# A change to a kernel

A Trainium2 kernel in raw Bass. Each change is traced through the code before it is run; then its result is given, and at the end why.

## The inputs

From the reference program:

~~~python
kernel_name = 'mk_recurrent_d1_jaxref_r4_6749d9'
~~~

The reference program's inputs, by name, type and shape:

~~~text
L0_attn_x: float32 [8, 512, 512]
L0_attn_Wq: float32 [512, 512]
L0_attn_bq: float32 [512]
L0_attn_Wk: float32 [512, 512]
L0_attn_bk: float32 [512]
L0_attn_Wv: float32 [512, 512]
L0_attn_bv: float32 [512]
L0_attn_Wo: float32 [512, 512]
L0_attn_bo: float32 [512]
L0_ffn_SU_ug: float32 [512]
L0_ffn_SU_dp: float32 [2048]
L0_ffn_Wscale_ug: float32 [4096]
L0_ffn_Wscale_dp: float32 [512]
L0_ffn_W_up: float32 [2048, 512]
L0_ffn_W_gate: float32 [2048, 512]
L0_ffn_W_down: float32 [512, 2048]
~~~

## The kernel

This version passes the check below. Parts that the changes do not touch are left out, as marked.

~~~python
from contextlib import ExitStack
import concourse.bass as bass
from concourse import mybir
F32 = mybir.dt.float32
F16 = mybir.dt.float16
BF16 = mybir.dt.bfloat16
I32 = mybir.dt.int32
ALU = mybir.AluOpType
ACT = mybir.ActivationFunctionType
AX_X = mybir.AxisListType.X
REDUCE_MAX = bass.bass_isa.ReduceOp.max
P = 128
CHUNKS, T, D = 8, 512, 512
F = 2048
HEAD_DIM = D // 16
KB = D // P
TB = T // P
NI = F // P
EPS = 1e-5
PAIRS = CHUNKS // 2
FP = NI // 2
QKV_GROUPS = 6
GROUPS = QKV_GROUPS + 2 * FP
PIECES = GROUPS + 2
LOADS = PIECES + 2 * KB
RING, LATER_RING = (1, 2, 3, 4, 0), (1, 2, 3, 4)
X_SCALE = 256.0
# ... lines 28 to 39 left out
HI, LO = 0, 1
B11, B21, B22, T1, T2, T3, T4 = range(7)
# ... lines 42 to 44 left out
P1, P6, P7, P4, P5, P3, P2 = range(7)
# ... lines 46 to 54 left out
C11, C22, C21, C12 = range(4)
GATE_ORDER = [(d, j) for j in (C11, C22, C21, C12) for d in range(2)]
OUT_ORDER = [(d, j) for d in range(2) for j in (C11, C22, C21, C12)]
# ... lines 58 to 63 left out
SEVEN_FROM, SEVEN = 2, 6
REST = FP - SEVEN
REST_BANKS = (6, 7)
R11, R21, R22, R12 = range(7, 11)
DOWN_SLOTS = (P1, P2, P6, P7, P5, R11, P4, P3)
DOWN_ORDER = [(d, m) for ms in ((P1, P2), (P6,), (P7,), (P5,), (R11,), (R21,), (R22,), (R12,), (P4,), (P3,))
              for d in range(2) for m in ms]
# ... lines 71 to 76 stand in the diff
FOLD_DOWN_AT, TAKE_DOWN_AT = (8, 10, 12, 13), (9, 11, 13, 14)
DOWN_HIGH_AT, DOWN_LOW_AT = 14, 15
# ... lines 79 to 86 left out
for _i in range(1, FP):
# ... lines 88 to 113 left out
ORDER = [at for g in range(PIECES) for at in group_order(g)]
def products_to(p, g, m):
    return len(ORDER) * (p - 1) + ORDER.index((g, m)) + 1
# ... lines 117 to 130 left out
ALL_LOADS = [(p, n) for p in range(1, PAIRS) for n in range(LOADS)]
def loads_into(p, n):
    to = ALL_LOADS.index((p, n)) + 1
# ... lines 134 to 148 left out
def build(nc, x, x_t, wk_t, wv_t, wq_t, wo_t, ug_t, down_t, vecs, ident_in, hada_in, signs_in, out):
# ... lines 150 to 158 stand in the diff
        def sem(name):
            return ctx_stack.enter_context(nc.semaphore(name))
        h_all = sb("h_all", [P, FP * 2048])
        raw_ug = h_all[:, :].rearrange("p (i m k n) -> p i m k n", i=FP, m=2, k=KB)
        h_late = h_all[:, 2048 * (FP - 2):].bitcast(F16)
        h = h_all[:, :].bitcast(F16).rearrange("p (i t s n) -> p i t s n", i=FP, t=4, s=2)
        ring = sb("ring", [P, 5, 4096], F16)
        xops = sb("xops", [P, 2, 2, 7, 512], F16)
        work = sb("work", [P, 15, 512])
        x_ln, t_sums = work[:, 0:8, :], work[:, 8:12, :]
        spread = work[:, 8:12, :].rearrange("p (m c) n -> p m c n", m=2)
        ctx = sb("ctx", [P, 9, 512])
# ... lines 171 to 226 left out
        bv_in = sb("bv_in", [P, KB])
        s_ugw, i_ugw = sb("s_ugw", [P, 4]), sb("i_ugw", [P, 4])
        s_ug, s_w, i_ug, i_w = s_ugw[:, 0:2], s_ugw[:, 2:4], i_ugw[:, 0:2], i_ugw[:, 2:4]
        su_out = sb("su_out", [P, 2, KB])
        su2, bound = sb("su2", [P, 1]), sb("bound", [P, NI])
        s_h, i_h = sb("s_h", [P, NI]), sb("i_h", [P, NI])
        gate_out, up_out = sb("gate_out", [P, NI]), sb("up_out", [P, NI])
        coef_down = sb("coef_down", [P, NI])
        coef_e = sb("coef_e", [P, NI])
        s_d, i_d, d_out = sb("s_d", [P, 1]), sb("i_d", [P, 1]), sb("d_out", [P, KB])
        stats = sb("stats", [P, 2 * TB, 6])
# ... lines 238 to 244 stand in the diff
        bank = [ctx_stack.enter_context(nc.psum_tensor(f"bank{i}", [P, 512], F32)) for i in range(8)]
# ... lines 246 to 249 left out
        mean_root_made, mean_root_stored, spread_loaded = sem("mean_root_made"), sem("mean_root_stored"), sem("spread_loaded")
        attn_raw_loaded = [sem(f"attn_raw_loaded{m}") for m in range(4)]
        ug_loaded = [sem(f"ug_loaded{i}") for i in range(FP)]
# ... lines 253 to 260 left out
        df_stored = sem("df_stored")
        unit_loaded = [sem(f"unit_loaded{u}") for u in range(2)]
# ... lines 263 to 287 left out
        plain_done, product_done = sem("plain_done"), sem("product_done")
# ... lines 289 to 293 left out
        unit_summed, unit_hi, unit_made = sem("unit_summed"), sem("unit_hi"), sem("unit_made")
# ... lines 295 to 297 left out
        quad_done, down_done, o_done = sem("quad_done"), sem("down_done"), sem("o_done")
# ... lines 299 to 328 left out
        def rest_weight(slot, half, e, i, s):
            at = 2048 * half + 256 * (REST * e + i - SEVEN) + 128 * s
            return ring[:, slot, at:at + 128]
        def unit_part(u, a):
# ... lines 333 to 339 stand in the diff
            return unit_sums(u)[:, o // 2, 256 * (o % 2):256 * (o % 2) + 256].rearrange("p (k n) -> p k n", k=2)
        def unit_out(u):
            return unit_part(u, 2).rearrange("p c (m s n) -> p c m s n", m=4, s=2)
        def raw_down(e):
            return ring[:, 3 + e % 2, :].bitcast(F32).rearrange("p (k n) -> p k n", k=NI)
        def free_tokens(b0, b1, dt):
            return xops[:, :, :, b0:b1, :].rearrange("p a s b n -> p (a s) (b n)").bitcast(dt)
        fly_down = free_tokens(T3, T4 + 1, F32).rearrange("p r (k n) -> p r k n", k=KB)
# ... lines 348 to 391 left out
        def wait_taken(eng, p, g, j):
            kind = kind_of(g)
# ... lines 394 to 401 left out
        def wait_free(eng, p, g, j):
# ... lines 403 to 405 left out
            if g >= GROUPS and p >= SEVEN_FROM:
                eng.wait_ge(seven_done, down_to(p, 1, P3))
# ... lines 408 to 417 left out
            kind = kind_of(g - 3)
# ... lines 419 to 427 left out
        def tile_in(eng, p, g, j):
# ... lines 429 to 431 left out
            if j == C21:
                eng.wait_ge(product_done, products_to(p, g, P4))
# ... lines 434 to 437 left out
        def _(sp):
# ... lines 439 to 460 left out
            def load_first_quad(n):
# ... lines 462 to 464 left out
                elif n >= 2:
                    sp.wait_ge(quad_done, n - 1)
                src = scr_d[QUADS[n % KB], :, :, :].rearrange("p e n -> p (e n)")
                sp.dma_start(ring[:, 3 + n % 2, :], src).then_inc(slot_loaded[3 + n % 2], 16)
            def wait_used(p, n):
                if n < GROUPS:
                    sp.wait_ge(product_done, products_to(p, n, P3))
# ... lines 472 to 474 left out
                elif p >= SEVEN_FROM:
                    sp.wait_ge(product_done, products_to(p, n - 2 * KB, P3))
                elif n < GROUPS + KB:
                    sp.wait_ge(quad_done, 2 * KB * p + n - GROUPS + 1)
                elif n < PIECES + KB:
                    sp.wait_ge(product_done, products_to(p, n - KB, P3))
                else:
                    sp.wait_ge(quad_done, 2 * KB * p + n - PIECES + 1)
            def load_seven(p, n):
                slot, m = slot_of(p, n), DOWN_SLOTS[n - GROUPS]
                if p == SEVEN_FROM:
                    for u in range(2):
                        sp.wait_ge(unit_stored[u], 16 * UNITS)
                if m == R11:
                    to = ring[:, slot, :].rearrange("p (c e n) -> p c e n", c=2, e=KB)
# ... lines 490 to 493 left out
                to = ring[:, slot, 0:512 * SEVEN].rearrange("p (d n) -> p d n", d=2)
                a = FACTORS[m][0]
                if a < A11:
                    for d in range(2):
                        sp.dma_start(to[:, d, :], scr_s[a, :, d, :]).then_inc(slot_loaded[slot], 16)
                    return
                r, half = ((0, 0), (0, 1), (1, 1))[a - A11]
                sp.dma_start(to[:, :, 0:1024], scr_d[2 * half, :, 2 * r:2 * r + 2, :]).then_inc(slot_loaded[slot], 16)
                sp.dma_start(to[:, :, 1024:256 * SEVEN], scr_d[2 * half + 1, :, 2 * r:2 * r + 2, 0:1024 - 256 * REST]) \
                    .then_inc(slot_loaded[slot], 16)
            def load(p, n):
# ... lines 505 to 508 left out
                elif slot in (3, 4):
                    sp.wait_ge(quad_done, 7 + slot - 3)
# ... lines 511 to 531 left out
                sp.dma_start(ring[:, slot, :], src).then_inc(slot_loaded[slot], 16)
            def load_x(p):
# ... lines 534 to 546 stand in the diff
                        sp.wait_ge(out_stored[t], 16 * c)
                        if c >= 2 and c % 2 == 0:
                            sp.wait_ge(product_done, products_to(c // 2, PIECES - 1, P3))
# ... lines 550 to 555 left out
                    sp.dma_start(out[c, t * P:(t + 1) * P, :], x_res[:, t, :]).then_inc(out_stored[t], 16)
            def load_pair_res(p):
# ... lines 558 to 565 stand in the diff
            for c in FIRST_CHUNKS:
                for t in range(TB):
                    sp.dma_start(x_ln[:, TB * c + t, :], x[c, t * P:(t + 1) * P, :]) \
# ... lines 569 to 583 left out
            for n in range(GROUPS):
# ... lines 585 to 597 left out
                if n == GROUPS - 3:
                    sp.wait_ge(flown, FP)
# ... lines 600 to 607 left out
                         ring[:, 0, :].rearrange("p (g n) -> p g n", g=2)).then_inc(o_stored, 16)
            load_res(0)
# ... lines 610 to 615 stand in the diff
            load_first_quad(2 * KB - 1)
            for p in range(1, PAIRS):
                for n in range(LOADS):
                    load(p, n)
                    if n == (len(RING) if p < SEVEN_FROM else len(LATER_RING)) - 1:
# ... lines 621 to 628 stand in the diff
                    load_res(2 * p)
                    store(2 * p)
# ... lines 631 to 637 stand in the diff
        def _(pool):
            pool.memset(minus_half[:, :], -0.5).then_inc(halves_set, 1)
            pool.wait_ge(halves_set, 1)
            def rstd_of(p):
                pool.wait_ge(var_ready, p)
                pool.tensor_tensor(rstd[:, :], var_eps[:, :], minus_half[:, :], ALU.pow).then_inc(rstd_ready, 1)
            def all_max(a, b):
                return pool.partition_all_reduce(amax_all[:, a:b], amax[:, a:b], P, REDUCE_MAX)
            def load_stats(p, c):
                if c:
                    pool.wait_ge(stats_taken, 2 * p - 1)
                elif p == 1:
                    pool.wait_ge(piece_made, GROUPS)
                    for s in range(4):
                        pool.wait_ge(stage_stored[s], 16 * FP)
# ... lines 653 to 658 left out
                pool.partition_all_reduce(ctx_max_all[:, :], ctx_max[:, 8:9], P, REDUCE_MAX) \
                    .then_inc(ctx_max_all_ready, 1)
# ... lines 661 to 678 stand in the diff
                to = scr_s[:, :, d, 512 * q:512 * q + 512].rearrange("o p n -> p o n")
                for a in range(2):
                    pool.dma_start(to[:, 2 * a:2 * a + 2, :],
                                   unit_part(u, 2)[:, a, :].rearrange("p (o n) -> p o n", o=2)).then_inc(unit_stored[u % 2], 16)
            def load_blocks(n):
                if n == S_RING:
                    pool.wait_ge(quad_done, 2 * KB)
# ... lines 686 to 725 left out
            for p in range(1, PAIRS):
                if 1 < p < PAIRS - 1:
                    load_stats(p + 1, 0)
                    load_stats(p + 1, 1)
                if p < PAIRS - 1:
# ... lines 731 to 742 stand in the diff
                act.wait_ge(attn_raw_loaded[m], 16)
# ... lines 744 to 747 left out
            def normalise_second(t):
                act.wait_ge(shift_made, 1)
                at = x_ln[:, TB * FIRST_CHUNKS[1] + t, :]
                act.activation(at, at, ACT.Identity, bias=shift[:, t:t + 1],
                               scale=rstd[:, TB * FIRST_CHUNKS[1] + t:TB * FIRST_CHUNKS[1] + t + 1]) \
                    .then_inc(xn_second_ready, 1)
            def first_x_high(a):
# ... lines 755 to 757 left out
                act.activation(xops[:, kk, HI, b, :], src[:, :], ACT.Copy).then_inc(x_hi, 1)
# ... lines 759 to 776 stand in the diff
                    act.wait_ge(plain_done, 4 * n - 8)
# ... lines 778 to 790 left out
            def ug_high(n, second):
                q, k0 = 2 * (n - QKV_GROUPS) + second, 0 if second else 2
                act.wait_ge(fold_done, q + 1)
                if q < 4:
                    act.wait_ge(normed, FP)
# ... lines 796 to 850 left out
            def down_high(e):
                for a in range(2):
                    act.wait_ge(d_scaled, 4 * e + 2 * a + 2)
                    if not a:
# ... lines 855 to 862 stand in the diff
                act.wait_ge(piece_stored[0], 16 * 8)
# ... lines 864 to 882 left out
            def unit_high(u):
                act.wait_ge(unit_summed, u + 1)
                if u >= 2:
# ... lines 886 to 891 stand in the diff
                wait_free(act, p, g, j)
                if g >= GROUPS:
                    take_o(p, g, j).then_inc(copied, 1)
                else:
                    act.activation(tile(g, j), chain_bank(g)[:, :], ACT.Copy).then_inc(copied, 1)
# ... lines 897 to 922 left out
            def hidden_high(p, g, j):
                i = (g - QKV_GROUPS) // 2
                act.wait_ge(h_made, 32 * p + 4 * i + j + 1)
                if p:
                    act.wait_ge(quad_done, 2 * KB * min(p, SEVEN_FROM))
# ... lines 928 to 931 left out
                if p == SEVEN_FROM:
                    for u in range(2):
                        act.wait_ge(unit_stored[u], 16 * UNITS)
# ... lines 935 to 938 left out
            def hidden_sums_high(p, i):
                g = QKV_GROUPS + 2 * i + 1
                act.wait_ge(hidden_summed, sums_of_hidden(p, i))
                act.activation(h[:, i, TILE_OF[C12], HI, :], tile(g, C12), ACT.Copy).then_inc(h_hi, 1)
# ... lines 943 to 948 left out
            def take(p, g, j):
                kind = kind_of(g)
# ... lines 951 to 958 left out
                elif kind == IS_O and j == C21:
                    act.wait_ge(product_done, products_to(p, g, P4))
# ... lines 961 to 988 left out
            def group(p, g):
# ... lines 990 to 996 left out
                if g and kind_of(g - 1) == IS_UP:
                    take(p, g - 1, C22)
                if g:
                    take(p, g - 1, C21)
                copy_sum(p, g, 2)
                if g + 1 < GROUPS:
                    copy_sum(p, g + 1, 0)
# ... lines 1004 to 1006 left out
                        load_late(late_sums(g - 1) + 1)
# ... lines 1008 to 1015 stand in the diff
                act.activation(down_tile(d, j), chain_bank(d)[:, :], ACT.Copy).then_inc(seven_copied, 1)
            def seven_gate(p, d, j):
# ... lines 1018 to 1021 left out
                else:
                    act.wait_ge(seven_summed, down_summed_to(p, d, {C11: "11", C22: "22", C12: "12"}[j]))
                    src = down_tile(d, j)
                act.activation(down_tile(d, j), src, ACT.Silu, scale=d_out[:, t:t + 1]).then_inc(gate_ready, 1)
            def seven_and_o(p):
# ... lines 1027 to 1034 left out
                if p < PAIRS - 1:
                    x_high(p + 1, 0)
                    t_high(p + 1, 0)
                    x_high(p + 1, 1)
                    t_high(p + 1, 1)
                for d, j in GATE_ORDER:
                    seven_gate(p, d, j)
# ... lines 1042 to 1053 stand in the diff
                    if t < TB - 1:
                        act.wait_ge(down_done, 3 * c + t + 1)
                    else:
                        act.wait_ge(quad_done, KB * c + KB)
# ... lines 1058 to 1061 left out
            def take_out(c):
                act.wait_ge(out_scaled, 1)
                for t in range(TB):
# ... lines 1065 to 1067 left out
                    elif t == 0:
                        for s in range(4):
                            act.wait_ge(stage_stored[s], 16 * FP)
# ... lines 1071 to 1104 left out
            for p in range(1, PAIRS):
                for g in range(GROUPS):
                    group(p, g)
                for j in (C22, C21, C12):
                    take(p, GROUPS - 1, j)
                if p >= SEVEN_FROM:
                    seven_and_o(p)
                    continue
# ... lines 1113 to 1127 stand in the diff
            class Chain:
                def __init__(self, counter):
                    self.counter, self.n = counter, 0
                def after(self, ins):
                    self.n += 1
                    ins.then_inc(self.counter, 1)
                    dve.wait_ge(self.counter, self.n)
# ... lines 1135 to 1180 left out
            def first_inverse_root():
# ... lines 1182 to 1185 left out
                for _ in range(NEWTON_STEPS):
                    prep.after(dve.scalar_tensor_tensor(newton[:, :], rstd[:, :], -0.5, rstd[:, :], ALU.mult, ALU.mult))
                    prep.after(dve.tensor_tensor(newton[:, :], newton[:, :], var_eps[:, :], ALU.mult))
                    prep.after(dve.scalar_tensor_tensor(rstd[:, :], newton[:, :], 1.5, rstd[:, :], ALU.add, ALU.mult))
            def scale_root():
                prep.after(dve.tensor_scalar(rstd[:, :], rstd[:, :], X_SCALE, None, ALU.mult))
            def second_shift():
                at = slice(TB * FIRST_CHUNKS[1], TB * FIRST_CHUNKS[1] + TB)
                dve.scalar_tensor_tensor(shift[:, :], mean_var[:, at, 0], -1.0, rstd[:, at], ALU.mult, ALU.mult) \
                    .then_inc(shift_made, 1)
            def normalise(t):
                dve.tensor_scalar(x_ln[:, t, :], x_ln[:, t, :], mean_var[:, t, 0:1], rstd[:, t:t + 1],
                                  ALU.subtract, ALU.mult).then_inc(xn_ready, 1)
# ... lines 1199 to 1208 stand in the diff
                    dve.wait_ge(x_t_loaded[c], 16 * p)
                    at = x_ln[:, KB * c:KB * c + KB, :]
                    mean, root = (spread[:, m, c, :].unsqueeze(1).to_broadcast([P, KB, T]) for m in range(2))
                    prep.after(dve.tensor_tensor(at, at, mean, ALU.subtract))
                    dve.tensor_tensor(at, at, root, ALU.mult).then_inc(x_made, 1)
            def first_x_high(a):
                kk, b = FIRST_BLOCKS[a]
                dve.wait_ge(xp_done, a + 1)
                dve.tensor_scalar(xops[:, kk, HI, b, :], bank[X_BANKS[kk, b]][:, :], 1.0, None, ALU.mult) \
                    .then_inc(x_mid_hi, 1)
            def first_x_low(a):
# ... lines 1220 to 1225 left out
                last = dve.tensor_tensor(xops[:, kk, LO, b, :], src[:, :], xops[:, kk, HI, b, :], ALU.subtract)
                if a % 4 == 1:
                    last.then_inc(x_half, 1)
# ... lines 1229 to 1235 stand in the diff
                else:
                    dve.wait_ge(x_made, 2 * p)
                prep.after(dve.tensor_tensor(t_sums[:, 0, :], b12, b11, ALU.subtract))
# ... lines 1239 to 1248 stand in the diff
                dve.wait_ge(x_hi, len(HIGH_BY_ACT) + 3 * n + 3)
                for a in range(2):
                    b = T1 + 2 * a
                    last = dve.tensor_tensor(xops[:, kk, LO, b:b + 2, :], t_sums[:, 2 * a:2 * a + 2, :],
                                             xops[:, kk, HI, b:b + 2, :], ALU.subtract)
                last.then_inc(x_ready, 1)
            def add(p, g, j):
                at, m = ((right_bank(g), P2), (left_bank(g), P5), None, (left_bank(g), P3))[j]
                dve.wait_ge(product_done, products_to(p, g, m))
                dve.wait_ge(copied, 3 * nth(p, g) + (1, 3, 0, 2)[j])
                if g >= GROUPS:
                    dve.scalar_tensor_tensor(o_tile(p, g, j), at[:, :], o_out[:, 0:1], o_tile(p, g, j),
                                             ALU.mult, ALU.add) \
                        .then_inc(summed, 1)
                else:
                    dve.tensor_tensor(tile(g, j), at[:, :], tile(g, j), ALU.add).then_inc(summed, 1)
# ... lines 1265 to 1282 left out
            def context(p, g, j):
# ... lines 1284 to 1286 left out
                elif p > SEVEN_FROM:
                    dve.wait_ge(product_done, products_to(p - 1, PIECES - 1, P3))
# ... lines 1289 to 1302 left out
            def hidden_low(p, g, j):
# ... lines 1304 to 1308 left out
                dve.tensor_tensor(at[:, LO, :], tile(g, j), at[:, HI, :], ALU.subtract).then_inc(h_ready, 1)
            def hidden_sums(p, i, part):
                g = QKV_GROUPS + 2 * i + 1
                b11, b22, b21, b12 = (tile(g, j) for j in (C11, C22, C21, C12))
# ... lines 1313 to 1316 left out
                else:
                    dve.tensor_tensor(b11, b22, b11, ALU.subtract)
                    dve.tensor_tensor(b21, b21, b22, ALU.subtract).then_inc(hidden_summed, 1)
            def hidden_sums_low(p, i):
# ... lines 1321 to 1323 left out
                dve.tensor_tensor(at[:, LO, :], tile(g, C12), at[:, HI, :], ALU.subtract).then_inc(h_ready, 1)
# ... lines 1325 to 1328 left out
            def use(p, g, j):
                kind = kind_of(g)
# ... lines 1331 to 1350 left out
            def split_ctx(p, n):
# ... lines 1352 to 1358 left out
                dve.scalar_tensor_tensor(at[:, LO, :], ctx_f(n), s_c[:, 0:1], at[:, HI, :],
                                         ALU.mult, ALU.subtract).then_inc(ctx_split, 1)
            def ctx_sums(p, kk):
                b11, b12, b21, b22 = (ctx_f(4 * kk + n) for n in range(KB))
# ... lines 1363 to 1372 left out
                dve.tensor_tensor(s4, b21, s2, ALU.subtract).then_inc(ct_made, 1)
# ... lines 1374 to 1392 left out
            def weight_scale(m):
# ... lines 1394 to 1400 left out
                dve.sem_inc(attn_scaled, 1)
            def attn_low(n):
# ... lines 1403 to 1405 left out
                dve.scalar_tensor_tensor(at[:, LO, :, :, :], attn_rows(raw_attn[m], n // 3), s_attn[:, m:m + 1],
                                         at[:, HI, :, :, :], ALU.mult, ALU.subtract).then_inc(piece_made, 1)
# ... lines 1408 to 1414 left out
            def s_sums(n):
                src = s_raw(n)
                to = s_sum(n)
                a11, a12, a21, a22 = (src[:, k:k + 2, r, :] for r in range(2) for k in (0, 2))
# ... lines 1419 to 1431 left out
                dve.tensor_tensor(to[:, S4, :, :], a12, to[:, S2, :, :], ALU.subtract).then_inc(s_summed, 1)
            def s_low(n):
                src, to = s_sum(n).rearrange("p o k n -> p (o k n)"), s_out(n)
# ... lines 1435 to 1442 left out
            def read_norms():
                dve.wait_ge(normed, FP)
# ... lines 1445 to 1462 left out
            def scale_hidden():
# ... lines 1464 to 1477 left out
                dve.sem_inc(coef_ready, 1)
# ... lines 1479 to 1499 left out
            def fold_low(i, m):
                dve.wait_ge(flown_hi, 2 * i + m + 1)
                dve.scalar_tensor_tensor(flown_low(i, m).rearrange("p (r n) -> p r n", r=2),
                                         raw_ug[:, i, m, :, :].rearrange("p (r k) n -> p r (k n)", r=2),
                                         s_w[:, m:m + 1], flown_high[:, 2 * m:2 * m + 2, :],
                                         ALU.mult, ALU.subtract).then_inc(flown_split, 1)
            def fly_down_level(e, level):
                raw, mid = raw_down(e).rearrange("p (r k) n -> p r k n", r=KB), fly_down
                src, dst = (mid, raw) if level % 2 else (raw, mid)
                if level == 0:
                    dve.wait_ge(d_squared, KB)
# ... lines 1511 to 1517 stand in the diff
                    low, high = (src[:, :, lows, :], src[:, :, highs, :])
# ... lines 1519 to 1522 left out
                dve.tensor_tensor(to_low, low, high, ALU.add)
                last = dve.tensor_tensor(to_high, low, high, ALU.subtract)
# ... lines 1525 to 1560 left out
            def o_scale():
# ... lines 1562 to 1565 left out
                dve.sem_inc(o_scaled, 1)
# ... lines 1567 to 1575 left out
            def gated(c, t):
# ... lines 1577 to 1597 left out
                dve.tensor_tensor(res_of(c, t), res_of(c, t), gate_of(c, t), ALU.add).then_inc(out_ready, 1)
            def pair_outputs(p, ns):
                for n in ns:
                    d, j = OUT_ORDER[n]
                    gated(2 * p + CHUNK_OF[j], d + 2 * ROW_OF[j])
            def seven_add(p, d, a):
                m, j, at = {"22a": (P5, C22, left_bank(d)), "11": (R11, C11, right_bank(d)),
                            "22": (R22, C22, bank[REST_BANKS[d]]), "12": (P3, C12, left_bank(d))}[a]
                dve.wait_ge(seven_done, down_to(p, d, m))
                dve.wait_ge(seven_copied, down_copied_to(p, d, {C11: P1, C12: P6, C22: P7}[j]))
                if a == "22":
# ... lines 1609 to 1616 stand in the diff
                dve.tensor_tensor(unit_sum(u, S3), a11, a21, ALU.subtract)
                prep.after(dve.tensor_tensor(unit_sum(u, S2), unit_sum(u, S1), a11, ALU.subtract))
                dve.tensor_tensor(unit_sum(u, S4), a12, unit_sum(u, S2), ALU.subtract).then_inc(unit_summed, 1)
            def unit_low(u):
                dve.wait_ge(unit_hi, u + 1)
                to = unit_out(u)
                dve.tensor_tensor(to[:, :, :, LO, :], unit_sums(u).rearrange("p c (m n) -> p c m n", m=4),
                                  to[:, :, :, HI, :], ALU.subtract).then_inc(unit_made, 1)
# ... lines 1625 to 1663 left out
            def group(p, g):
# ... lines 1665 to 1671 left out
                add(p, g, C11)
                if g >= 2 and in_seven(p, g - 2):
                    hidden_sums_low(p, (g - 2 - QKV_GROUPS) // 2)
                if g:
                    use(p, g - 1, C12)
# ... lines 1677 to 1679 left out
                add(p, g, C22)
                if g and in_seven(p, g - 1):
                    hidden_sums(p, i, 1)
# ... lines 1683 to 1695 stand in the diff
                    s_sums(late_sums(g))
                if p < PAIRS - 1:
# ... lines 1698 to 1702 left out
            def seven_and_o(p):
                if p < PAIRS - 1:
                    x_sums(p + 1, 0)
                    t_low(p + 1, 0)
# ... lines 1707 to 1716 left out
                add(p, GROUPS + 1, C11)
                add(p, GROUPS + 1, C22)
                pair_outputs(p, (2, 3))
                add(p, GROUPS + 1, C12)
            def last_sums(p):
                g = GROUPS - 1
                use(p, g, C22)
                hidden_low(p, g, C11)
                use(p, g, C21)
                hidden_low(p, g, C22)
                add(p, g, C12)
# ... lines 1728 to 1733 stand in the diff
            scale_root()
# ... lines 1735 to 1779 left out
            t_low(1, 1)
            s_low(S_EARLY + 4)
            outputs(1)
            for p in range(1, PAIRS):
# ... lines 1784 to 1787 left out
                if p < PAIRS - 1:
                    normalise_pair(p + 1)
# ... lines 1790 to 1810 stand in the diff
        def _(pe):
            def plain_tile(g, j):
                at, r, c = first_piece(g), ROW_OF[j], CHUNK_OF[j]
                terms = [(kk, dh, s, xs) for kk in range(2) for dh in range(2) for s, xs in ((HI, HI), (HI, LO), (LO, HI))]
                for n, (kk, dh, s, xs) in enumerate(terms):
                    mm = pe.matmul(plain_bank(g, j)[:, :], at[:, s, 2 * dh + kk, r, :],
                                   xops[:, kk, xs, PLAIN_B[dh][c], :],
# ... lines 1818 to 1910 left out
            def product(p, g, m):
# ... lines 1912 to 1921 left out
                to = chain_bank(g) if m in (P1, P6, P7, P4) else right_bank(g) if m == P2 else left_bank(g)
# ... lines 1923 to 1929 left out
                mm.then_inc(product_done, 1)
# ... lines 1931 to 1964 left out
            def seven(p, d, m):
# ... lines 1966 to 1980 left out
                to = chain_bank(d) if m in (P1, P6, P7, P4) else right_bank(d) if m == P2 else left_bank(d)
# ... lines 1982 to 1992 left out
            def rest(p, d, m):
# ... lines 1994 to 1996 left out
                if m == R11:
                    pe.wait_ge(slot_loaded[slot], 16 * loads_into(p, n))
                    pe.wait_ge(h_ready, 32 * p + 4 * FP)
# ... lines 2000 to 2007 left out
                to = {R11: right_bank(d), R21: chain_bank(d), R22: bank[REST_BANKS[d]], R12: left_bank(d)}[m]
# ... lines 2009 to 2078 left out
            def down_part(c, a, ts):
# ... lines 2080 to 2102 left out
                elif ts[-1] == TB - 1:
                    mm.then_inc(quad_done, 1)
# ... lines 2105 to 2107 left out
            def out_product(c, t):
                if c == 0 and t == 0:
# ... lines 2110 to 2112 left out
                    pe.wait_ge(stage_made, 4 * FP)
# ... lines 2114 to 2186 left out
~~~

## The check

Each version is built for the chip and then run in the instruction-level simulator with its race detector on. The run must end, and the outputs must be finite and agree with the reference within bounds. A version can fail by a data race, a semaphore race, a deadlock, NaN or inf, wrong values, a read of memory that it has not written, or a refusal by the build. The simulator fills memory that was never written with NaN and refuses most reads of bytes that still belong to an earlier tile.

## Change 1, to the kernel above

~~~diff
--- before.py
+++ after.py
@@ -71,6 +71,7 @@
 DOWN_COPIES = ((0, P1), (1, P1), (0, P6), (1, P6), (0, P7), (1, P7))
 DOWN_SUMS = [(d, a) for a in ("22a", "11", "22", "12") for d in range(2)]
 UNITS = SEVEN
+LATE_OUTS = {0: (4,), 1: (5,), 4: (6, 7)}
 PROBE, SQUARE_DOWN_AT = (2, 3, 0, 1), (15, 16, 19, 20)
 DOWN_FROM, DOWN_EVERY = 20, 16
 FLY_DOWN_AT, SCALE_DOWN_AT = (1, 2, 3, 4), 4
@@ -150,9 +151,9 @@
     scr_g = nc.dram_tensor("scr_g", (PIECES, P, 4096), F16, kind="Internal").ap()
     scr_f = nc.dram_tensor("scr_f", (2 * FP, P, 1024), F32, kind="Internal").ap()
     scr_d = nc.dram_tensor("scr_d", (KB, P, KB, 1024), F16, kind="Internal").ap()
-    scr_df = nc.dram_tensor("scr_df", (KB, P, 2048), F32, kind="Internal").ap()
+    scr_u = nc.dram_tensor("scr_u", (FP, P, 2, 2, 256), F32, kind="Internal").ap()
     scr_s = nc.dram_tensor("scr_s", (4, P, 2, 256 * SEVEN), F16, kind="Internal").ap()
-    scr_m = nc.dram_tensor("scr_m", (2, 2 * TB, P), F32, kind="Internal").ap()
+    scr_m = nc.dram_tensor("scr_m", (4 * TB, P), F32, kind="Internal").ap()
     with ExitStack() as ctx_stack:
         def sb(name, shape, dt=F32):
             return ctx_stack.enter_context(nc.sbuf_tensor(name, shape, dt))
@@ -238,7 +239,7 @@
         mean_var = sb("mean_var", [P, 2 * TB, 2])
         var_eps, rstd = sb("var_eps", [P, 2 * TB]), sb("rstd", [P, 2 * TB])
         newton, shift = sb("newton", [P, 2 * TB]), sb("shift", [P, TB])
-        mean_root = sb("mean_root", [P, 2, 2 * TB])
+        mean_root, mean_root_t = sb("mean_root", [P, 32]), sb("mean_root_t", [P, 32])
         ctx_max, ctx_max_all = sb("ctx_max", [P, 9]), sb("ctx_max_all", [P, 1])
         s_c, i_c = sb("s_c", [P, 1]), sb("i_c", [P, 1])
         o_in, o_out = sb("o_in", [P, 1]), sb("o_out", [P, 1])
@@ -333,7 +334,7 @@
             i0, at = ((0, 2), (2, 2), (4, 2), (6, 2), (4, 0), (6, 0))[3 * (u % 2) + a]
             return h[:, i0:i0 + 2, at, :, :].rearrange("p c s n -> p c (s n)")
         def unit_raw(u):
-            return unit_part(u, 0).bitcast(F32).rearrange("p c (k r n) -> p c k r n", k=2, r=2)
+            return unit_part(u, 0).bitcast(F32).rearrange("p r (h k n) -> p r h k n", h=2, k=2)
         def unit_sums(u):
             return unit_part(u, 1).bitcast(F32)
         def unit_sum(u, o):
@@ -534,13 +535,15 @@
                 sp.wait_ge(h_ready, 32 * p)
                 for c in range(2):
                     sp.dma_start(x_ln[:, KB * c:KB * c + KB, :], x_t[2 * p + c, :, :, :]).then_inc(x_t_loaded[c], 16)
+            def store_stats(p):
+                sp.wait_ge(mean_root_made, p)
+                for b in range(KB):
+                    sp.dma_start(scr_m[:, 32 * b:32 * b + 32], mean_root_t[32 * b:32 * b + 4 * TB, :]) \
+                        .then_inc(mean_root_stored, 16)
             def spread_stats(p):
-                sp.wait_ge(mean_root_made, p)
-                sp.dma_start(scr_m.rearrange("m t p -> p m t"), mean_root[:, :, :], allow_slow_non_contiguous=True) \
-                    .then_inc(mean_root_stored, 16)
-                sp.wait_ge(mean_root_stored, 16 * p)
+                sp.wait_ge(mean_root_stored, 64 * p)
                 sp.dma_start(spread.rearrange("p m c n -> p (m c n)"),
-                             scr_m.rearrange("m t p -> (m t p)").partition_broadcast(P)).then_inc(spread_loaded, 16)
+                             scr_m.rearrange("t p -> (t p)").partition_broadcast(P)).then_inc(spread_loaded, 16)
             def load_res(c):
                 for t in range(TB):
                     if c:
@@ -558,8 +561,9 @@
                 for c in range(2):
                     for t in range(TB):
                         sp.dma_start(res_of(2 * p + c, t), x_t[2 * p + c, :, t, :]).then_inc(res_loaded[c], 16)
-            def store_pair(p):
-                for n, (d, j) in enumerate(OUT_ORDER):
+            def store_pair(p, ns):
+                for n in ns:
+                    d, j = OUT_ORDER[n]
                     c, t = 2 * p + CHUNK_OF[j], d + 2 * ROW_OF[j]
                     sp.wait_ge(out_ready, 8 * p + n + 1)
                     sp.dma_start(out[c, t * P:(t + 1) * P, :], res_of(c, t)).then_inc(out_stored[t], 16)
@@ -610,6 +614,8 @@
             for n in range(KB, 2 * KB - 1):
                 load_first_quad(n)
                 if n == KB:
+                    store_stats(1)
+                elif n == KB + 1:
                     spread_stats(1)
             store(0)
             load_res(1)
@@ -621,8 +627,11 @@
                         if p <= SEVEN_FROM:
                             store(2 * p - 1)
                         else:
-                            store_pair(p - 1)
+                            store_pair(p - 1, range(6))
+                    if p > SEVEN_FROM and n == 7:
+                        store_pair(p - 1, (6, 7))
                     if n == GROUPS + (4 if p < SEVEN_FROM else 3) and p < PAIRS - 1:
+                        store_stats(p + 1)
                         load_x(p + 1)
                         spread_stats(p + 1)
                 if p < SEVEN_FROM:
@@ -631,7 +640,7 @@
                     load_res(2 * p + 1)
                 else:
                     load_pair_res(p)
-            store_pair(PAIRS - 1)
+            store_pair(PAIRS - 1, range(8))
             for t in range(TB):
                 sp.wait_ge(out_stored[t], 16 * CHUNKS)
         @block.gpsimd
@@ -661,18 +670,6 @@
             def down_bound(n):
                 pool.wait_ge(d_squared, n + 1)
                 all_max(M_DOWN + n, M_DOWN + n + 1).then_inc(d_bounded, 1)
-            def load_unit(u):
-                d, q = u % 2, u // 2
-                if u < 2:
-                    pool.wait_ge(quad_done, 3 * KB)
-                    pool.wait_ge(df_stored, 16 * KB)
-                else:
-                    pool.wait_ge(unit_summed, u - 1)
-                for r in range(2):
-                    src = scr_df[d + 2 * r, :, :].rearrange("p (c k n) -> p c k n", c=2, k=FP)
-                    for half in range(2):
-                        pool.dma_start(unit_raw(u)[:, half, :, r, :], src[:, half, 2 * q:2 * q + 2, :]) \
-                            .then_inc(unit_loaded[u % 2], 16)
             def store_unit(u):
                 d, q = u % 2, u // 2
                 pool.wait_ge(unit_made, u + 1)
@@ -731,12 +728,8 @@
                     rstd_of(p + 1)
                 ctx_max_of(p)
                 if p == SEVEN_FROM - 1:
-                    load_unit(0)
-                    load_unit(1)
                     for u in range(UNITS):
                         store_unit(u)
-                        if u + 2 < UNITS:
-                            load_unit(u + 2)
         @block.scalar
         def _(act):
             def square_attn(m):
@@ -759,18 +752,16 @@
             def x_high(p, kk):
                 act.wait_ge(x_made, 2 * p)
                 if not kk:
-                    if p > SEVEN_FROM:
-                        act.wait_ge(product_done, products_to(p - 1, GROUPS - 1, P3))
-                    else:
-                        act.wait_ge(product_done, len(ORDER) * (p - 1))
                     if p == 1:
                         act.wait_ge(plain_done, 4 * GROUPS)
+                    else:
+                        act.wait_ge(product_done, products_to(p - 1, GROUPS - 1, P3))
                 act.activation(xops[:, kk, HI, B11:B21 + 1, :], x_ln[:, kk:kk + 3:2, :], ACT.Copy).then_inc(x_hi, 1)
                 act.activation(xops[:, kk, HI, B22, :], x_ln[:, KB + 2 + kk, :], ACT.Copy).then_inc(x_hi, 1)
             def t_high(p, kk):
                 act.wait_ge(t_made, 2 * p + kk - 1)
                 if p == 1:
-                    act.wait_ge(df_stored, 16 * KB)
+                    act.wait_ge(df_stored, 64 * KB)
                 act.activation(xops[:, kk, HI, T1:T4 + 1, :], t_sums, ACT.Copy).then_inc(x_hi, 1)
             def wait_half_slot(n):
                 if n >= 3:
@@ -855,8 +846,10 @@
                         act.wait_ge(d_folded, 4 * e + 4)
                     act.activation(made_down(e)[:, 8 * a:8 * a + 8, HI, :].rearrange("p (r k) n -> p r k n", r=2),
                                    fly_down[:, 2 * a:2 * a + 2, :, :], ACT.Copy).then_inc(d_hi, 1)
-                act.dma_start(scr_df[e, :, :].rearrange("p (r k n) -> p r k n", r=KB, k=KB), fly_down) \
-                    .then_inc(df_stored, 16)
+                for j in range(KB):
+                    half, q0 = j // 2, 2 * (j % 2)
+                    to = scr_u[2 * q0 + e % 2:2 * q0 + 4:2, :, e // 2, half, :].rearrange("q p n -> p q n")
+                    act.dma_start(to, fly_down[:, j, :, :].rearrange("p (q k) n -> p q (k n)", q=2)).then_inc(df_stored, 16)
             def o_high():
                 act.wait_ge(o_scaled, 1)
                 act.wait_ge(plain_done, 4 * GROUPS)
@@ -886,6 +879,14 @@
                     act.wait_ge(unit_stored[u % 2], 32 * (u // 2))
                 act.activation(unit_out(u)[:, :, :, HI, :], unit_sums(u).rearrange("p c (m n) -> p c m n", m=4),
                                ACT.Copy).then_inc(unit_hi, 1)
+            def load_unit(u):
+                if u < 2:
+                    act.wait_ge(quad_done, 3 * KB)
+                    act.wait_ge(df_stored, 64 * KB)
+                else:
+                    act.wait_ge(unit_summed, u - 1)
+                act.dma_start(unit_part(u, 0).bitcast(F32), scr_u[u, :, :, :, :].rearrange("p r h n -> p r (h n)")) \
+                    .then_inc(unit_loaded[u % 2], 16)
             def copy_sum(p, g, n):
                 j = (C11, C12, C22)[n]
                 act.wait_ge(product_done, products_to(p, g, (P1, P6, P7)[n]))
@@ -1008,8 +1009,6 @@
                 if g:
                     take(p, g - 1, C12)
                 take(p, g, C11)
-                if p == SEVEN_FROM and g < UNITS - 4:
-                    unit_high(4 + g)
             def seven_copy(p, d, m):
                 act.wait_ge(seven_done, down_to(p, 1, P1) if m == P1 else down_to(p, d, m))
                 j = {P1: C11, P6: C12, P7: C22}[m]
@@ -1042,12 +1041,23 @@
                 o_groups(p)
             def o_groups(p):
                 g = GROUPS
-                for n in range(3):
-                    copy_sum(p, g, n)
+                copy_sum(p, g, 0)
+                if p < SEVEN_FROM:
+                    x_high(p + 1, 0)
+                copy_sum(p, g, 1)
+                copy_sum(p, g, 2)
                 copy_sum(p, g + 1, 0)
                 take(p, g, C21)
+                if p < SEVEN_FROM:
+                    t_high(p + 1, 0)
                 copy_sum(p, g + 1, 1)
+                if p < SEVEN_FROM:
+                    unit_high(0)
+                    load_unit(2)
                 copy_sum(p, g + 1, 2)
+                if p < SEVEN_FROM:
+                    unit_high(1)
+                    load_unit(3)
                 take(p, g + 1, C21)
             def silu_outs(c):
                 for t in range(TB):
@@ -1113,15 +1123,17 @@
                 ctx_high(p, 0)
                 ctx_high(p, 1)
                 silu_outs(2 * p)
+                load_unit(0)
+                load_unit(1)
                 o_groups(p)
-                x_high(p + 1, 0)
-                t_high(p + 1, 0)
-                unit_high(0)
                 x_high(p + 1, 1)
-                unit_high(1)
+                unit_high(2)
+                load_unit(4)
                 t_high(p + 1, 1)
-                unit_high(2)
                 unit_high(3)
+                load_unit(5)
+                unit_high(4)
+                unit_high(5)
                 silu_outs(2 * p + 1)
         @block.vector
         def _(dve):
@@ -1199,10 +1211,10 @@
             def means_and_roots(p):
                 dve.wait_ge(rstd_ready, p)
                 if p > 1:
-                    dve.wait_ge(mean_root_stored, 16 * (p - 1))
-                dve.tensor_scalar(mean_root[:, 0, :], mean_var[:, :, 0], 1.0, None, ALU.mult)
-                prep.after(dve.tensor_scalar(mean_root[:, 1, :], rstd[:, :], X_SCALE, None, ALU.mult))
-                dve.sem_inc(mean_root_made, 1)
+                    dve.wait_ge(mean_root_stored, 64 * (p - 1))
+                dve.tensor_scalar(mean_root[:, 0:2 * TB], mean_var[:, :, 0], 1.0, None, ALU.mult)
+                prep.after(dve.tensor_scalar(mean_root[:, 2 * TB:4 * TB], rstd[:, :], X_SCALE, None, ALU.mult))
+                dve.transpose(mean_root_t[:, :], mean_root[:, :]).then_inc(mean_root_made, 1)
             def normalise_pair(p):
                 dve.wait_ge(spread_loaded, 16 * p)
                 for c in range(2):
@@ -1229,7 +1241,9 @@
                 elif a % 4 == 3:
                     last.then_inc(x_ready, 1)
             def x_sums(p, kk):
-                n = 2 * p + kk - 2
+                x_adds(p, kk)
+                x_low(p, kk)
+            def x_adds(p, kk):
                 b11, b21, b12, b22 = (x_ln[:, k, :] for k in (kk, 2 + kk, KB + kk, KB + 2 + kk))
                 if kk:
                     dve.wait_ge(x_ready, 2 * p + 1)
@@ -1239,10 +1253,12 @@
                 dve.tensor_tensor(t_sums[:, 2, :], b22, b12, ALU.subtract)
                 prep.after(dve.tensor_tensor(t_sums[:, 1, :], b22, t_sums[:, 0, :], ALU.subtract))
                 dve.tensor_tensor(t_sums[:, 3, :], b21, t_sums[:, 1, :], ALU.subtract).then_inc(t_made, 1)
+            def x_low(p, kk):
+                n = 2 * p + kk - 2
                 dve.wait_ge(x_hi, len(HIGH_BY_ACT) + 3 * n + 2)
                 dve.tensor_tensor(xops[:, kk, LO, B11:B21 + 1, :], x_ln[:, kk:kk + 3:2, :],
                                   xops[:, kk, HI, B11:B21 + 1, :], ALU.subtract)
-                dve.tensor_tensor(xops[:, kk, LO, B22, :], b22, xops[:, kk, HI, B22, :], ALU.subtract)
+                dve.tensor_tensor(xops[:, kk, LO, B22, :], x_ln[:, KB + 2 + kk, :], xops[:, kk, HI, B22, :], ALU.subtract)
             def t_low(p, kk):
                 n = 2 * p + kk - 2
                 dve.wait_ge(t_made, n + 1)
@@ -1511,7 +1527,7 @@
                     dve.wait_ge(d_loaded[e], 16 if e < 2 else 32)
                     if e:
                         dve.wait_ge(d_made, e)
-                        dve.wait_ge(df_stored, 16 * e)
+                        dve.wait_ge(df_stored, 64 * e)
                 lows = (slice(0, KB, 2), slice(0, 2))[level % 2]
                 highs = (slice(1, KB, 2), slice(2, KB))[level % 2]
                 if level < 2:
@@ -1609,8 +1625,8 @@
                     dve.wait_ge(seven_summed, down_summed_to(p, d, "22a"))
                 dve.tensor_tensor(down_tile(d, j), at[:, :], down_tile(d, j), ALU.add).then_inc(seven_summed, 1)
             def unit_add(u):
-                a11, a12, a21, a22 = (unit_raw(u)[:, half, :, r, :] for r in range(2) for half in range(2))
-                dve.wait_ge(unit_loaded[u % 2], 64 * (u // 2 + 1))
+                a11, a12, a21, a22 = (unit_raw(u)[:, r, half, :, :] for r in range(2) for half in range(2))
+                dve.wait_ge(unit_loaded[u % 2], 16 * (u // 2 + 1))
                 if u >= 2:
                     dve.wait_ge(unit_made, u - 1)
                 prep.after(dve.tensor_tensor(unit_sum(u, S1), a21, a22, ALU.add))
@@ -1683,13 +1699,8 @@
                 if g:
                     hidden_low(p, g - 1, C12)
                 use(p, g, C11)
-                if p > SEVEN_FROM and g < 2:
-                    pair_outputs(p - 1, (4 + 2 * g, 5 + 2 * g))
-                if p == SEVEN_FROM and g < UNITS - 4:
-                    unit_add(4 + g)
-                    unit_low(3 + g)
-                    if g == UNITS - 5:
-                        unit_low(4 + g)
+                if p > SEVEN_FROM and g in LATE_OUTS:
+                    pair_outputs(p - 1, LATE_OUTS[g])
                 if p == 1 and late_sums(g - 1) is not None:
                     s_low(late_sums(g - 1))
                 if p == 1 and late_sums(g) is not None:
@@ -1728,6 +1739,7 @@
                 use(p, g, C12)
                 hidden_low(p, g, C21)
                 hidden_low(p, g, C12)
+            dve.memset(mean_root[:, :], 0.0)
             dve.memset(ones[:, :], 1.0).then_inc(ones_set, 1)
             first_stats()
             first_inverse_root()
@@ -1790,21 +1802,31 @@
                 if p >= SEVEN_FROM:
                     seven_and_o(p)
                     continue
-                for g in (GROUPS, GROUPS + 1):
-                    for j in (C11, C22, C12):
-                        add(p, g, j)
+                g = GROUPS
+                add(p, g, C11)
+                x_adds(p + 1, 0)
+                add(p, g, C22)
+                x_low(p + 1, 0)
+                unit_add(0)
+                add(p, g, C12)
+                add(p, g + 1, C11)
+                unit_add(1)
+                add(p, g + 1, C22)
+                unit_low(0)
+                add(p, g + 1, C12)
+                t_low(p + 1, 0)
                 outputs(2 * p)
-                x_sums(p + 1, 0)
-                t_low(p + 1, 0)
-                unit_add(0)
-                x_sums(p + 1, 1)
-                unit_add(1)
-                unit_low(0)
-                t_low(p + 1, 1)
                 unit_add(2)
                 unit_low(1)
+                x_sums(p + 1, 1)
                 unit_add(3)
                 unit_low(2)
+                t_low(p + 1, 1)
+                unit_add(4)
+                unit_low(3)
+                unit_add(5)
+                unit_low(4)
+                unit_low(5)
                 outputs(2 * p + 1)
             pair_outputs(PAIRS - 1, range(4, 8))
         @block.tensor
~~~

### Trace

1. Hunks in order.
- `LATE_OUTS` is added: outputs 4, 5 and (6,7) move to g = 0, 1 and 4.
- DRAM: `scr_df` becomes `scr_u` (8,P,2,2,256), and `scr_m` becomes (16,P).
- SBUF: `mean_root` is [P,32] and `mean_root_t` is new.
- `unit_raw` has axes p r h k n.
- SP: `store_stats` is split from `spread_stats`, with 4 DMAs; `store_pair(p, ns)` is split 6+2.
- Pool: `load_unit` is removed. ACT: `load_unit` is added with one DMA.
- `x_high` waits change. `df_stored` is now 64 per e.
- ACT unit work and x work move into `o_groups`; DVE mirrors this with `x_adds`/`x_low`.
- DVE: `means_and_roots` ends in a transpose; `mean_root` gets a memset.

2. Statistics layout. Is token order kept? Columns 0:8 hold means and 8:16 roots. Transposing in 32x32 blocks gives `mean_root_t[32b+c, i] = mean_root[32b+i, c]`. The DMA takes `mean_root_t[32 * b:32 * b + 4 * TB, :]`, shape [16,32], into `scr_m[:, 32b:32b+32]`. So `scr_m[c, token]` is flat c*128+token, 2048 values, matching `p (m c n)` = 2*2*512. The Trainium skill gives VectorE exactly this grid of independently transposed 32x32 blocks, from SBUF to SBUF. Whether the builder takes fp32 here is not stated, but no printed line is against it.

3. Are columns 16:32 of `mean_root` written before the transpose reads them? `dve.memset(mean_root[:, :], 0.0)` is first in the DVE stream. Many completed `prep.after` waits follow it. The skill warns that back-to-back same-engine reads can be stale; here the root write is waited for by `prep.after`, and the mean write precedes it. Nothing unwritten is read.

4. Counts. Four DMAs give 64 per p. SP waits `64 * p` before the spread, and DVE waits `64 * (p - 1)` before rewriting. These are full totals, so no partial count is used. The transpose itself carries `mean_root_made`, so SP's read is ordered after it. Could store p+1 overwrite `scr_m` during spread read p? DVE waited `spread_loaded` 16p in `normalise_pair(p)`, which its loop places before the statistics of the next pair. Closed as far as printed.

5. First spread. n runs 4, 5, 6: store after n=4, spread after n=5. `load_first_quad(5)` waits quad_done 4, chunk 0's last quad, whose slot was loaded at n=3. No printed line makes that quad depend on pair 1's normalised x. The DVE order in 1735-1779 is left out.

6. `scr_u` mapping. `fly_down` is [P,4,4,128]. The old flat block j*4+k was read as c = j//2, k' = 4*(j%2)+k, and unit q takes k' = 2q and 2q+1. So q = 2*(j%2)+k//2. New: `q0 = 2 * (j % 2)`, slice `2*q0+e%2 : 2*q0+4 : 2`. For e=1, j=1 this is {5,7}, units d=1, q=2 and 3, as required. For e=3, j=2: units {1,3}, r=1, half=1. Old: d=1, r=1, c=1. Equal. Units 6 and 7 are written but never read. The load is [P,2,512] on both sides, and `unit_raw` splits (h k n) = 2*2*128. `unit_add` draws a11, a12, a21, a22 with r outer and half inner, indexed `[:, r, half]`. Values match.

7. `df_stored`: 4 DMAs per e. The printed waits are 64*e, 64*KB and 64*KB. All printed uses agree.

8. Unit semaphores. The load is one DMA, so `16 * (u // 2 + 1)`. Loads 0, 2, 4 share `unit_loaded[0]`; load 2 waits `unit_summed` 1, after `unit_add(0)` had waited 16. So no two are in flight on one semaphore. Raw region reuse is protected by the same wait. `unit_high(u)` waits `32 * (u // 2)`: two store DMAs per unit. Final 96 = `16 * UNITS`. Units 0 and 1 wait quad_done 12, which `silu_outs(2)` already reached, and all units reuse the same six h parts.

9. Deadlock walk for p=1. ACT: loads 0,1; copy(22,0), x_high(2,0), copy 1, copy 2, copy(23,0), take(22,C21), t_high(2,0), copy(23,1), high0, load2, copy(23,2), high1, load3, take(23,C21), x_high(2,1), high2, load4, t_high(2,1), high3, load5, high4, high5.
DVE: add C11, x_adds, add C22, x_low, unit_add0, add C12, add(23,C11), unit_add1, add(23,C22), low0, add(23,C12), t_low, outputs(2), add2, low1, x_sums(2,1), add3, low2, t_low(2,1), add4, low3, add5, low4, low5.
- x_high(2,0) needs x_made 4, from `normalise_pair(2)` before the adds. SP's stats follow load n=26, which is freed by piece 21.
- t_high(2,0) needs t_made 3, given by x_adds before add C22.
- add(23,C22) needs copy(23,2), behind high0 and load2; both need summed 1, already given.
- unit_add(2) needs made 1: low0 precedes it. low2 needs high2, which needs summed 3 and `unit_stored[0]` 32, from unit 0 made earlier.
- t_high(2,1) needs t_made 4, from x_sums(2,1) before add3.
- unit_add(5) needs made 4: low3 precedes. high4 needs stored 64, from unit 2. high5 needs stored 64, from unit 3.
No cycle.

10. Pool. Removing `load_unit` takes away its waits on quad_done, df_stored and unit_summed; ACT now makes all three. `store_unit` still waits `unit_made`. Nothing is left unfed.

11. `x_high(2,0)` used to wait `len(ORDER) * (p - 1)` and now waits `products_to(1, 21, P3)`. Do o products read xops? Pair 3's x_high already ran under this wait with o groups of pair 2 pending, and `plain_tile` shows xops as the token operand. Line 1912-1921 is left out; the printed evidence favours safety. `x_low` waits x_hi +2, and x_high's increments are two per kk, so counts keep their order: x_high, t_high, x_high, t_high.

12. t_sums. x_adds(2,0) writes it after normalise read the spread and waited. x_adds(2,1) waits x_ready 5, from t_low(2,0). If chunk 2's gates shared these bytes the earlier write would hurt, but `gate_of` is left out.

13. Late outputs, p=3. out_ready order stays 4,5,6,7. SP waits out_ready 22 after load n=3; DVE gives output 5 at g=1, needing pieces 0 to 2. SP waits 24 after load n=7; DVE gives it at g=4, needing piece 4. No cycle. Are their inputs alive until g=4? For g >= GROUPS ACT waits for the last down product, which suggests that o tiles sit in h, and h is rewritten only from g=7, behind later work in the DVE stream. The home of `down_tile` is left out; if it were the three-group tile ring, g=2 would collide. This stays open.

14. Weighing. All mappings, counts and the interleaving close. The riskiest new access is the delayed read of outputs 6 and 7 at g=4; its closing line is not printed. Next is the earlier x_high write, closed by `products_to(p - 1, GROUPS - 1, P3)`. No printed line shows a fault, so the forecast is a pass with moderate confidence; a race on the gate tiles is the main alternative.

Verdict before the run: it passes the check (chance of passing: 69 in 100).

### Result

The version passed the check. It also gave the right result on a Trainium2 chip.

## Why change 1 passed

A near version deadlocked:

~~~text
DeadlockException: Deadlock detected!
simulate(): machine quiescent with 7 timeline(s) still parked — deadlock:
  Core 0: SP waits for DVE, DVE waits for ACT, ACT waits for PE, PE waits for SP.
  Core 0: SP is stuck at I-522 (DMACopy, kernel.py:568): out_ready (Sem252) is 22 and must be >= 23. DVE I-6400 (TensorTensor, kernel.py:1611) would add 1, but comes 21 instructions after I-6365, where DVE is stuck; 9 more instructions would add to it.
[cut]
~~~

From that version to this one:

~~~diff
--- before.py
+++ after.py
@@ -562,6 +562,7 @@
                     for t in range(TB):
                         sp.dma_start(res_of(2 * p + c, t), x_t[2 * p + c, :, t, :]).then_inc(res_loaded[c], 16)
-            def store_pair(p):
-                for n, (d, j) in enumerate(OUT_ORDER):
+            def store_pair(p, ns):
+                for n in ns:
+                    d, j = OUT_ORDER[n]
                     c, t = 2 * p + CHUNK_OF[j], d + 2 * ROW_OF[j]
                     sp.wait_ge(out_ready, 8 * p + n + 1)
@@ -627,5 +628,7 @@
                             store(2 * p - 1)
                         else:
-                            store_pair(p - 1)
+                            store_pair(p - 1, range(6))
+                    if p > SEVEN_FROM and n == 7:
+                        store_pair(p - 1, (6, 7))
                     if n == GROUPS + (4 if p < SEVEN_FROM else 3) and p < PAIRS - 1:
                         store_stats(p + 1)
@@ -638,5 +641,5 @@
                 else:
                     load_pair_res(p)
-            store_pair(PAIRS - 1)
+            store_pair(PAIRS - 1, range(8))
             for t in range(TB):
                 sp.wait_ge(out_stored[t], 16 * CHUNKS)
~~~

The easiest place to break was SP's store of pair 2's last outputs inside pair 3's loads. Each wait there blocks every later load, and DVE gives outputs 6 and 7 only at g = 4, through `LATE_OUTS = {0: (4,), 1: (5,), 4: (6, 7)}`. `LATER_RING` has four slots, so `store_pair(p - 1, range(6))` runs after load n = 3. Its last wait is 8·2 + 5 + 1 = 22, met at g = 1. The wait for 23 and 24 stands behind `if p > SEVEN_FROM and n == 7:`, by when loads 4 to 7 have been issued.

The near version called `store_pair(p - 1)` for all eight after n = 3. Its message shows `out_ready` at 22 with 23 needed: outputs 0 to 5 were done, and SP stood at output 6. DVE reaches output 6 only after `add(p, g, C11)` of g = 4, which needs ACT's copy and PE's product of piece 4. SP had not issued load 4. The message gives the engine cycle; that PE's wait was for piece 4's load is likely, since it names no PE instruction.

The rule comes from the code and the message: a wait in SP's stream must not need a load that follows it there. The kernel before the change gave these outputs at g = 0 and 1, within the loads already issued.

The trace in hindsight. Step 13 decided it: "SP waits 24 after load n=7; DVE gives it at g=4, needing piece 4." The recount gives 22 and 24, and load 4 precedes the second wait. It did not spell out what the same wait after n = 3 would do. Step 9's "freed by piece 21" rests on the left-out `slot_of`, step 11 on left-out product lines, step 12 on `gate_of`, step 4 partly on left-out loop lines, and step 13's place for `down_tile` is a guess. The pass settles the open doubts of steps 2, 12 and 13 for the simulator: the transpose was accepted, and no race on the gate tiles was found. The chip gave the right result too, though that run does not prove freedom from races.

To carry over. When compute that frees or fills a buffer is moved to a later group and there needs a load that follows the waits for it in the load queue's stream, move those waits behind that load as well. Count which piece that compute needs, and check that its load is issued before the wait.
